# A change to a kernel

A Trainium2 kernel in Tile for eight cores. Each change is traced through the code before it is run; then its result is given, and at the end why.

## The inputs

From the reference program:

~~~python
kernel_name = 'mk_decoder_postln_d1_seqx_r4_689a29'
~~~

The reference program's inputs, by name, type and shape, before any split over the cores:

~~~text
x: bfloat16 [8, 256, 512]
fside_S2_0: bfloat16 [256]
ctx_2048: bfloat16 [8, 256, 512]
L0_attn_q1_w: bfloat16 [512, 512]
L0_attn_k1_w: bfloat16 [512, 512]
L0_attn_q2_w: bfloat16 [512, 512]
L0_attn_k2_w: bfloat16 [512, 512]
L0_attn_v_w: bfloat16 [512, 512]
L0_attn_o_w: bfloat16 [512, 512]
L0_attn_lambda_param: bfloat16 [16]
L0_xattn_k: bfloat16 [32, 512]
L0_ffn_w1: bfloat16 [1365, 512]
L0_ffn_w3: bfloat16 [1365, 512]
L0_ffn_w2: bfloat16 [512, 1365]
~~~

## The kernel

This version passes the check below.

~~~python
import math
import concourse.bass as bass
import concourse.tile as tile
from concourse import mybir
BF = mybir.dt.bfloat16
F32 = mybir.dt.float32
ACT = mybir.ActivationFunctionType
ALU = mybir.AluOpType
AX = mybir.AxisListType
P = 128
GROUPS = [list(range(8))]
HID = 1365
HS = 684
HP = 2 * HS
CH = 114
NCH = 12
W1O, W3O, W2O = 0, HS, 2 * HS
FF = 2 * HS + NCH * 64
MAGIC = 192.0
def input_shard_spec():
    ax = ("core_a", "core_b", "hbm")
    return {
        "x": (ax, None, None),
        "ctx_2048": (ax, None, None),
        "L0_ffn_w1": (None, ("core_a", "core_b")),
        "L0_ffn_w3": (None, ("core_a", "core_b")),
        "L0_ffn_w2": (ax, None),
    }
def kernel(tc, ins, outs):
    nc = tc.nc
    out = outs[0]
    x_d, ctx_d = ins["x"], ins["ctx_2048"]
    skip_d, lam_d, kc_d = ins["fside_S2_0"], ins["L0_attn_lambda_param"], ins["L0_xattn_k"]
    w1_d, w3_d, w2_d = ins["L0_ffn_w1"], ins["L0_ffn_w3"], ins["L0_ffn_w2"]
    WN = ["q1", "k1", "q2", "k2", "v", "o"]
    w_d = {n: ins["L0_attn_%s_w" % n] for n in WN}
    scale = 1.0 / math.sqrt(32.0)
    def rev(ap):
        st = [list(q) for q in ap.ap]
        return bass.AP(ap.tensor, ap.offset + (st[-1][1] - 1) * st[-1][0], st[:-1] + [[-st[-1][0], st[-1][1]]])
    import contextlib
    with contextlib.ExitStack() as es:
        cp = es.enter_context(tc.sbuf_pool(name="const", bufs=1))
        wk = es.enter_context(tc.sbuf_pool(name="work", bufs=2))
        b8 = es.enter_context(tc.sbuf_pool(name="big8", bufs=3))
        psS = es.enter_context(tc.psum_pool(name="psS", bufs=3))
        psM = es.enter_context(tc.psum_pool(name="psM", bufs=2))
        dp = es.enter_context(tc.tile_pool(name="dram", bufs=1, space=bass.MemoryType.DRAM))
        wz = cp.tile([P, 512], BF, name="wz")
        nc.vector.memset(wz[:], 0.0)
        ident = cp.tile([P, P], BF, name="ident")
        nc.gpsimd.affine_select(out=ident[:], in_=wz[:, 0:P], compare_op=ALU.not_equal, fill=1.0, base=0,
                                pattern=[[-1, P]], channel_multiplier=1)
        warm = psM.tile([P, 512], F32, name="psm")
        for i in range(10):
            nc.tensor.matmul(warm[:], lhsT=wz[:, 0:P], rhs=wz[:], start=True, stop=True)
        x_sb = cp.tile([P, 2, 512], BF, name="x_sb")
        nc.sync.dma_start(out=x_sb[:], in_=x_d[0].rearrange("(t p) d -> p t d", p=P))
        wn = {}
        for g in range(3):
            t = b8.tile([P, 2, 4, 512], BF, name="wn%d" % g, tag="big8")
            for j in range(2):
                n = WN[2 * g + j]
                wn[n] = t[:, j]
                nc.sync.dma_start(out=t[:, j], in_=w_d[n].rearrange("(c p) d -> p c d", p=P))
        pid = nc.sync.partition_id()
        w13s = []
        half = pid % 2
        for w, nm in ((w1_d, "w1s"), (w3_d, "w3s")):
            t = cp.tile([CH, 6, P], BF, name=nm)
            nc.gpsimd.memset(t[96:CH, 5, :], 0.0)
            nc.sync.dma_start(
                out=t[:, 0:5, :], in_=w[bass.ds(half * HS, 5 * CH), :].rearrange("(c p) d -> p c d", p=CH)
            )
            nc.sync.dma_start(out=t[0:CH - 3, 5, :], in_=w[bass.ds(half * HS + 5 * CH, CH - 3), :])
            nc.sync.dma_start(out=t[CH - 3:CH, 5, :], in_=w[HS - 3:HS, :], cond=half < 1)
            w13s.append(t)
        w1s, w3s = w13s
        w2s = cp.tile([64, HP], BF, name="w2s")
        nc.vector.memset(w2s[:, HID:HP], 0.0)
        nc.sync.dma_start(out=w2s[:, 0:HID], in_=w2_d[:, :])
        ctx_sb = cp.tile([P, 2, 512], BF, name="ctx_sb")
        nc.sync.dma_start(out=ctx_sb[:], in_=ctx_d[0].rearrange("(t p) d -> p t d", p=P))
        skip_sb = cp.tile([P, 2], BF, name="skip_sb")
        with nc.allow_non_contiguous_dma(reason="256 values"):
            nc.sync.dma_start(out=skip_sb[:], in_=skip_d.rearrange("(t p) -> p t", p=P))
        lam_sb = cp.tile([P, 16], BF, name="lam_sb")
        nc.sync.dma_start(out=lam_sb[:], in_=bass.AP(lam_d, 0, [[0, P], [1, 16]]))
        ksb = cp.tile([32, 512], BF, name="ksb")
        nc.sync.dma_start(out=ksb[:], in_=kc_d[:, :])
        krev = cp.tile([32, 640], BF, name="krev")
        nc.gpsimd.memset(krev[:, 512:640], 0.0)
        nc.gpsimd.tensor_copy(out=krev[:, 0:512], in_=rev(ksb[:]))
        kpad = dp.tile([32, 640], BF, name="kpad")
        nc.sync.dma_start(out=kpad[:], in_=krev[:])
        G = cp.tile([P, 32, 512], BF, name="G")
        x1rep = cp.tile([P, 16, 512], BF, name="x1rep")
        def load_g(g):
            kp = kpad[:]
            nc.sync.dma_start(
                out=G[:, 8 * g:8 * g + 8, :],
                in_=bass.AP(kp.tensor, kp.offset + 8 * g * 640, [[1, P], [640, 8], [1, 512]]),
            )
        load_g(0)
        load_g(1)
        for h2 in range(2):
            for j in range(8):
                nc.sync.dma_start(
                    out=x1rep[64 * h2 + 8 * j:64 * h2 + 8 * j + 8, :, :],
                    in_=bass.AP(ctx_d, 8 * h2 * 512, [[512, 8], [16 * 512, 16], [1, 512]]),
                )
        load_g(2)
        load_g(3)
        ones = cp.tile([P, P], BF, name="ones")
        nc.vector.memset(ones[:], 1.0)
        onesf = cp.tile([P, P], F32, name="onesf")
        nc.vector.memset(onesf[:], 1.0)
        Bs = cp.tile([P, 16], BF, name="Bs")
        nc.gpsimd.affine_select(out=Bs[:], in_=ones[:, 0:16], compare_op=ALU.is_ge, fill=0.0, base=0,
                                pattern=[[-8, 16]], channel_multiplier=1)
        nc.gpsimd.affine_select(out=Bs[:], in_=Bs[:], compare_op=ALU.is_ge, fill=0.0, base=7,
                                pattern=[[8, 16]], channel_multiplier=-1)
        Sel = cp.tile([P, 8, P], BF, name="Sel")
        nc.vector.memset(Sel[:], 0.0)
        for pp in range(8):
            nc.vector.tensor_copy(out=Sel[:, pp, 16 * pp:16 * pp + 16], in_=Bs[:])
        BD = cp.tile([P, 16, 8], BF, name="BD")
        nc.vector.tensor_copy(out=BD[:], in_=Bs[:].unsqueeze(2).to_broadcast([P, 16, 8]))
        mhalf = cp.tile([P, 1], F32, name="mhalf")
        nc.vector.memset(mhalf[:], -0.5)
        negm = []
        for i in range(2):
            t = cp.tile([P, 2, P], BF, name="negm%d" % i)
            nc.vector.memset(t[:], 0.0)
            negm.append(t)
        def tr(o, i):
            k = i.shape[0]
            nc.tensor.transpose(o, i, ident[:k, :k])
        xT = cp.tile([P, 4, 256], BF, name="xT")
        ps = psM.tile([P, 4, 256], BF, name="psm")
        for t in range(2):
            for c in range(4):
                tr(ps[:, c, t * P:(t + 1) * P], x_sb[:, t, c * P:(c + 1) * P])
        nc.vector.tensor_copy(out=xT[:], in_=ps[:])
        evq = [0]
        def evac(o, i):
            evq[0] += 1
            if evq[0] % 2:
                nc.vector.tensor_copy(out=o, in_=i)
            else:
                nc.scalar.copy(out=o, in_=i)
        wT = {}
        def transpose_w(n):
            wT[n] = wk.tile([P, 4, 512], BF, name="wT_" + n, tag="wT", bufs=3)
            ps = psS.tile([P, 4, 512], BF, name="pss")
            for dc in range(4):
                for ec in range(4):
                    tr(ps[:, dc, ec * P:(ec + 1) * P], wn[n][:, ec, dc * P:(dc + 1) * P])
                if dc % 2:
                    evac(wT[n][:, dc - 1:dc + 1, :], ps[:, dc - 1:dc + 1, :])
        qk = {}
        for n in WN[:4]:
            transpose_w(n)
            qk[n] = cp.tile([P, 4, 256], BF, name="p_" + n)
            ps = psS.tile([P, 4, 256], F32, name="pss")
            for ec in range(4):
                for dc in range(4):
                    nc.tensor.matmul(ps[:, ec, :], lhsT=wT[n][:, dc, ec * P:(ec + 1) * P], rhs=xT[:, dc, :],
                                     start=(dc == 0), stop=(dc == 3))
                if ec % 2:
                    evac(qk[n][:, ec - 1:ec + 1, :], ps[:, ec - 1:ec + 1, :])
        transpose_w("v")
        va = cp.tile([P, 2, 16, 33], BF, name="va")
        nc.vector.memset(va[:, :, :, 32:33], 1.0)
        ps = psS.tile([P, 2, 512], F32, name="pss")
        for t in range(2):
            for dc in range(4):
                nc.tensor.matmul(ps[:, t, :], lhsT=xT[:, dc, t * P:(t + 1) * P], rhs=wT["v"][:, dc, :],
                                 start=(dc == 0), stop=(dc == 3))
            evac(va[:, t, :, 0:32], ps[:, t, :].rearrange("p (h e) -> p h e", h=16))
        sums = cp.tile([P, 4], F32, name="sums")
        nc.vector.memset(sums[:], 0.0)
        junk = wk.tile([P, NCH * P], BF, name="junk", tag="gT")
        for i, (t, n, f) in enumerate(((w1s, CH, 768), (w3s, CH, 768), (w2s, 64, HP))):
            src = t[:].rearrange("p c d -> p (c d)") if i < 2 else t[:]
            nc.scalar.activation(out=junk[:n, :f], in_=src, func=ACT.Abs, accum_out=sums[:n, i:i + 1])
        psx = psM.tile([1, 4], F32, name="psm")
        nc.tensor.matmul(psx[:], lhsT=onesf[:, 0:1], rhs=sums[:], start=True, stop=True)
        s_own = cp.tile([1, 4], F32, name="s_own")
        nc.vector.tensor_copy(out=s_own[:], in_=psx[:])
        s_all = cp.tile([1, 8, 4], F32, name="s_all")
        with tc.collective(replica_groups=GROUPS, shared_outs=[s_all[:]], sems=1, stream="s") as cc:
            inc = cc.remote_dma_broadcast_einops(s_all[:], s_own[:], remote_sem=cc.sems[0], repeat="R p f -> S p R f")
            cc.wait_inc(cc.sems[0], inc, acquire=[s_all[:]])
        s_red = cp.tile([1, 4], F32, name="s_red")
        nc.vector.tensor_reduce(out=s_red[:], in_=s_all[:].rearrange("p r f -> p f r"), axis=AX.X, op=ALU.add)
        psx = psM.tile([P, 4], F32, name="psm")
        nc.tensor.matmul(psx[:], lhsT=onesf[0:1, :], rhs=s_red[:], start=True, stop=True)
        sc = cp.tile([P, 4], F32, name="sc")
        nc.vector.tensor_scalar(out=sc[:], in0=psx[:], scalar1=1.0 / (HID * 512), scalar2=None, op0=ALU.mult)
        rsc = cp.tile([P, 4], F32, name="rsc")
        nc.vector.reciprocal(out=rsc[:, 0:3], in_=sc[:, 0:3])
        s23 = cp.tile([P, 1], F32, name="s23")
        nc.vector.tensor_tensor(out=s23[:], in0=sc[:, 1:2], in1=sc[:, 2:3], op=ALU.mult)
        for i, (t, n) in enumerate(((w1s, CH), (w3s, CH), (w2s, 64))):
            v = t[:].rearrange("p c d -> p (c d)") if i < 2 else t[:]
            nc.vector.tensor_scalar(out=v, in0=v, scalar1=rsc[:n, i:i + 1], scalar2=MAGIC, op0=ALU.mult, op1=ALU.add)
            nc.vector.tensor_scalar(out=v, in0=v, scalar1=MAGIC - 1, scalar2=MAGIC + 1, op0=ALU.max, op1=ALU.min)
        own = cp.tile([P, FF], BF, name="own")
        nc.vector.memset(own[96:P, W2O:FF], 0.0)
        for t, off in ((w1s, W1O), (w3s, W3O)):
            ps = psM.tile([P, 6, CH], BF, name="psm")
            for c in range(6):
                tr(ps[:, c, :], t[:, c, :])
            nc.vector.tensor_scalar(out=own[:, off:off + HS], in0=ps[:].rearrange("p a b -> p (a b)"),
                                    scalar1=-MAGIC, scalar2=None, op0=ALU.add)
        ps = psM.tile([CH, NCH, 64], BF, name="psm")
        for c in range(NCH):
            tr(ps[:, c, :], w2s[:, CH * c:CH * c + CH])
        nc.vector.tensor_scalar(out=own[0:CH, W2O:FF], in0=ps[:].rearrange("p a b -> p (a b)"),
                                scalar1=-MAGIC, scalar2=None, op0=ALU.add)
        fw = cp.tile([P, 8, FF], BF, name="fw")
        with tc.collective(replica_groups=GROUPS, shared_outs=[fw[:]], sems=1, stream="w") as cc:
            inc = cc.remote_dma_broadcast_einops(fw[:], own[:], remote_sem=cc.sems[0], repeat="R p f -> S p R f")
            cc.wait_inc(cc.sems[0], inc, acquire=[fw[:]])
        transpose_w("o")
        x2e = cp.tile([P, 2, 4, P, 8], BF, name="x2e")
        ps = psM.tile([P, 2, 4, P], BF, name="psm")
        for t in range(2):
            for c in range(4):
                tr(ps[:, t, c, :], ctx_sb[:, t, c * P:(c + 1) * P])
        cT = cp.tile([P, 2, 4, P], BF, name="cT")
        nc.vector.tensor_copy(out=cT[:], in_=ps[:])
        for t in range(2):
            for c in range(4):
                nc.gpsimd.tensor_copy(out=x2e[:, t, c], in_=cT[:, t, c].unsqueeze(2).to_broadcast([P, P, 8]))
        ctxs = cp.tile([P, 2, 512], BF, name="ctxs")
        skf = cp.tile([P, 2], F32, name="skf")
        nc.vector.tensor_copy(out=skf[:], in_=skip_sb[:])
        for t in range(2):
            nc.vector.tensor_scalar(out=ctxs[:, t], in0=ctx_sb[:, t], scalar1=skf[:, t:t + 1], scalar2=None, op0=ALU.mult)
        def layernorm(y, o):
            st = wk.tile([P, 6], F32, name="st")
            nc.vector.bn_stats(out=st[:], in_=y)
            mv = wk.tile([P, 2], F32, name="mv")
            nc.vector.bn_aggr(out=mv[:], in_=st[:])
            rs = wk.tile([P, 1], F32, name="rs")
            ve = wk.tile([P, 1], F32, name="ve")
            nc.vector.tensor_scalar(out=ve[:], in0=mv[:, 1:2], scalar1=1e-5, scalar2=None, op0=ALU.add)
            nc.gpsimd.tensor_tensor(out=rs[:], in0=ve[:], in1=mhalf[:], op=ALU.pow)
            nc.vector.tensor_scalar(out=o, in0=y, scalar1=mv[:, 0:1], scalar2=rs[:], op0=ALU.subtract, op1=ALU.mult)
        gi = [0]
        last_exp = [None]
        x1ns, x2ns = {}, {}
        def attention(t):
            tq = slice(t * P, (t + 1) * P)
            att = wk.tile([P, 512], BF, name="att")
            for ec in range(4):
                nm = negm[gi[0] % 2]
                gi[0] += 1
                for i0 in (0, 2):
                    s1 = psS.tile([P, 2, 2, 256], F32, name="pss")
                    for a in range(2):
                        for i in (i0, i0 + 1):
                            rg = slice(32 * i, 32 * i + 32)
                            nc.tensor.matmul(s1[:, i - i0, a, :], lhsT=qk["q%d" % (a + 1)][rg, ec, tq],
                                             rhs=qk["k%d" % (a + 1)][rg, ec, :], start=True, stop=True)
                    nc.vector.tensor_reduce(out=nm[:].rearrange("p a (i z) -> p i a z", z=32)[:, i0:i0 + 2, :, 0],
                                            in_=s1[:], axis=AX.X, op=ALU.max, negate=True)
                pst = psM.tile([P, 2, P], BF, name="psm")
                for a in range(2):
                    tr(pst[:, a, :], nm[:, a, :])
                nmT = wk.tile([P, 2, P], BF, name="nmT")
                nc.vector.tensor_copy(out=nmT[:], in_=pst[:])
                av = psM.tile([P, 2, 4, 33], F32, name="psm")
                for i0 in (0, 2):
                    s2 = psS.tile([P, 2, 2, 2, P], F32, name="pss")
                    for a in range(2):
                        for kc in range(2):
                            for i in (i0, i0 + 1):
                                rg = slice(32 * i, 32 * i + 32)
                                nc.tensor.matmul(s2[:, i - i0, a, kc, :],
                                                 lhsT=qk["k%d" % (a + 1)][rg, ec, kc * P:(kc + 1) * P],
                                                 rhs=qk["q%d" % (a + 1)][rg, ec, tq], start=True, stop=False)
                            for i in (i0, i0 + 1):
                                nc.tensor.matmul(s2[:, i - i0, a, kc, :], lhsT=ones[32 * i:32 * i + 1, :],
                                                 rhs=nmT[32 * i:32 * i + 1, a, :], start=False, stop=True)
                    pT = wk.tile([P, 2, 2, 2, P], BF, name="pT")
                    last_exp[0] = nc.scalar.activation(out=pT[:], in_=s2[:], func=ACT.Exp, scale=scale)
                    for i in (i0, i0 + 1):
                        for a in range(2):
                            for kc in range(2):
                                nc.tensor.matmul(av[:, a, i, :], lhsT=pT[:, i - i0, a, kc, :],
                                                 rhs=va[:, kc, 4 * ec + i, :], start=(kc == 0), stop=(kc == 1))
                rc = wk.tile([P, 2, 4], F32, name="rc")
                nc.vector.reciprocal(out=rc[:], in_=av[:, :, :, 32])
                nc.vector.tensor_tensor(out=rc[:, 1], in0=rc[:, 1], in1=lam_sb[:, 4 * ec:4 * ec + 4], op=ALU.mult)
                tm = wk.tile([P, 2, 4, 32], F32, name="tm")
                nc.vector.tensor_tensor(out=tm[:], in0=av[:, :, :, 0:32],
                                        in1=rc[:].unsqueeze(3).to_broadcast([P, 2, 4, 32]), op=ALU.mult)
                nc.vector.tensor_tensor(out=att[:, ec * P:(ec + 1) * P].rearrange("p (i e) -> p i e", i=4),
                                        in0=tm[:, 0], in1=tm[:, 1], op=ALU.subtract)
            pst = psM.tile([P, 4, P], BF, name="psm")
            for c in range(4):
                tr(pst[:, c, :], att[:, c * P:(c + 1) * P])
            aT = wk.tile([P, 4, P], BF, name="aT")
            nc.scalar.copy(out=aT[:], in_=pst[:])
            po = psM.tile([P, 512], F32, name="psm")
            nc.tensor.matmul(po[:], lhsT=ident[:], rhs=x_sb[:, t], start=True, stop=False)
            for c in range(4):
                nc.tensor.matmul(po[:], lhsT=aT[:, c, :], rhs=wT["o"][:, c, :], start=False, stop=(c == 3))
            x1ns[t] = wk.tile([P, 512], BF, name="x1n")
            layernorm(po[:], x1ns[t][:])
        def convolution(t):
            x1n = x1ns[t]
            pst = psM.tile([P, 4, P], BF, name="psm")
            for c in range(4):
                tr(pst[:, c, :], x1n[:, c * P:(c + 1) * P])
            vT = wk.tile([P, 4, P], BF, name="vT", tag="aT")
            nc.vector.tensor_copy(out=vT[:], in_=pst[:])
            for c in range(4):
                kv = x2e[:, t, c].rearrange("p (h j) i -> p h j i", h=16)
                nc.vector.tensor_tensor(
                    out=kv, in0=kv,
                    in1=vT[:, c].rearrange("p (h i) -> p h i", h=16).unsqueeze(2).to_broadcast([P, 16, 8, 8]),
                    op=ALU.mult)
            xv = wk.tile([P, 512], BF, name="xv")
            nc.vector.tensor_tensor(out=xv[:], in0=x1n[:], in1=ctxs[:, t], op=ALU.mult)
            pc = psM.tile([P, 512], F32, name="psm")
            nc.tensor.matmul(pc[:], lhsT=BD[:].rearrange("p a b -> p (a b)"), rhs=xv[:], start=True, stop=True)
            zs = wk.tile([P, 512], BF, name="zs")
            nc.vector.tensor_tensor(out=zs[:], in0=pc[:], in1=ctx_sb[:, t], op=ALU.mult)
            for p2 in range(4):
                yc = psS.tile([P, 2, 512], F32, name="pss")
                for u in range(2):
                    for mc in range(4):
                        for h2 in range(2):
                            hl = 4 * p2 + 2 * u + h2
                            nc.tensor.matmul(yc[64 * h2:64 * h2 + 64, u, 0:512 - mc * P],
                                             lhsT=x2e[:, t, mc, 8 * hl:8 * hl + 8, :].rearrange("p j i -> p (j i)"),
                                             rhs=G[:, 16 * t + hl, mc * P:512], start=(mc == 0), stop=(mc == 3))
                ys = wk.tile([P, 2, 512], BF, name="ys")
                nc.scalar.copy(out=ys[:], in_=rev(yc[:]))
                xr = x1rep[:, 8 * t + 2 * p2:8 * t + 2 * p2 + 2]
                nc.vector.tensor_tensor(out=xr, in0=ys[:], in1=xr, op=ALU.mult)
            pz = psM.tile([P, 512], F32, name="psm")
            nc.tensor.matmul(pz[:], lhsT=ident[:], rhs=zs[:], start=True, stop=False)
            nc.tensor.matmul(pz[:], lhsT=ident[:], rhs=x1n[:], start=False, stop=False)
            for pp in range(8):
                nc.tensor.matmul(pz[:], lhsT=Sel[:, pp, :], rhs=x1rep[:, 8 * t + pp], start=False, stop=(pp == 7))
            x2ns[t] = wk.tile([P, 512], BF, name="x2n")
            layernorm(pz[:], x2ns[t][:])
        def ffn(t):
            x2n = x2ns[t]
            pst = psM.tile([P, 4, P], BF, name="psm")
            for c in range(4):
                tr(pst[:, c, :], x2n[:, c * P:(c + 1) * P])
            x2T = wk.tile([P, 4, P], BF, name="x2T", tag="aT")
            nc.vector.tensor_copy(out=x2T[:], in_=pst[:])
            gT = wk.tile([P, NCH, P], BF, name="gT", tag="gT")
            for j0 in range(0, NCH, 4):
                hh = psS.tile([P, 2, 4, P], F32, name="pss")
                for u, off in enumerate((W1O, W3O)):
                    for j in range(j0, j0 + 4):
                        for c in range(4):
                            o = off + CH * (j % 6)
                            nc.tensor.matmul(hh[:, u, j - j0, :], lhsT=fw[:, 2 * c + j // 6, o:o + P], rhs=x2T[:, c, :],
                                             start=(c == 0), stop=(c == 3))
                sg = wk.tile([P, 4, P], BF, name="sg")
                with tc.issue_after(last_exp[0].ins):
                    nc.scalar.activation(out=sg[:], in_=hh[:, 0], func=ACT.Silu, scale=sc[:, 0:1])
                nc.vector.scalar_tensor_tensor(out=gT[:, j0:j0 + 4], in0=hh[:, 1], scalar=s23[:], in1=sg[:],
                                               op0=ALU.mult, op1=ALU.mult)
            pf = psM.tile([P, 512], F32, name="psm")
            nc.tensor.matmul(pf[:], lhsT=ident[:], rhs=x2n[:], start=True, stop=False)
            for j in range(NCH):
                nc.tensor.matmul(pf[:], lhsT=gT[0:CH, j, :], rhs=fw[0:CH, :, W2O + 64 * j:W2O + 64 * j + 64],
                                 start=False, stop=(j == NCH - 1))
            fin = wk.tile([P, 512], BF, name="fin")
            layernorm(pf[:], fin[:])
            allo = b8.tile([P, 8, 512], BF, name="allo", tag="big8")
            with tc.collective(replica_groups=GROUPS, shared_outs=[allo[:]], sems=1, stream="o%d" % t) as cc:
                inc = cc.remote_dma_broadcast_einops(allo[:], fin[:], remote_sem=cc.sems[0], repeat="R p f -> S p R f")
                cc.wait_inc(cc.sems[0], inc, acquire=[allo[:]])
            nc.sync.dma_start(out=out[:, t * P:(t + 1) * P, :].rearrange("r p l -> p r l"), in_=allo[:])
        attention(0)
        convolution(0)
        attention(1)
        convolution(1)
        ffn(0)
        ffn(1)
~~~

## The check

Each version is built for the chip and then run in the instruction-level simulator with its race detector on. The run must end, and the outputs must be finite and agree with the reference within bounds. A version can fail by a data race, a semaphore race, a deadlock, NaN or inf, wrong values, a read of memory that it has not written, or a refusal by the build. The simulator fills memory that was never written with NaN and refuses most reads of bytes that still belong to an earlier tile. Tile gives a tile its slot at its first write; tiles of one tag take their slots in the order in which the code first writes them, while other ready work may be reordered; a deadlock over slots is found when the kernel is built.

## Change 1, to the kernel above

~~~diff
--- before.py
+++ after.py
@@ -60,9 +60,12 @@
         for g in range(3):
             t = b8.tile([P, 2, 4, 512], BF, name="wn%d" % g, tag="big8")
             for j in range(2):
-                n = WN[2 * g + j]
-                wn[n] = t[:, j]
-                nc.sync.dma_start(out=t[:, j], in_=w_d[n].rearrange("(c p) d -> p c d", p=P))
+                wn[WN[2 * g + j]] = t[:, j]
+        for lo, hi in ((0, 1), (1, 4)):
+            for n in WN[:5]:
+                eng = nc.scalar if n in ("q2", "k2") else nc.sync
+                eng.dma_start(out=wn[n][:, lo:hi],
+                              in_=w_d[n][lo * P:hi * P, :].rearrange("(c p) d -> p c d", p=P))
         pid = nc.sync.partition_id()
         w13s = []
         half = pid % 2
@@ -79,6 +82,7 @@
         w2s = cp.tile([64, HP], BF, name="w2s")
         nc.vector.memset(w2s[:, HID:HP], 0.0)
         nc.sync.dma_start(out=w2s[:, 0:HID], in_=w2_d[:, :])
+        nc.sync.dma_start(out=wn["o"], in_=w_d["o"].rearrange("(c p) d -> p c d", p=P))
         ctx_sb = cp.tile([P, 2, 512], BF, name="ctx_sb")
         nc.sync.dma_start(out=ctx_sb[:], in_=ctx_d[0].rearrange("(t p) d -> p t d", p=P))
         skip_sb = cp.tile([P, 2], BF, name="skip_sb")
@@ -129,8 +133,8 @@
         mhalf = cp.tile([P, 1], F32, name="mhalf")
         nc.vector.memset(mhalf[:], -0.5)
         negm = []
-        for i in range(2):
-            t = cp.tile([P, 2, P], BF, name="negm%d" % i)
+        for i in range(3):
+            t = cp.tile([P, P], BF, name="negm%d" % i)
             nc.vector.memset(t[:], 0.0)
             negm.append(t)
         def tr(o, i):
@@ -142,103 +146,115 @@
             for c in range(4):
                 tr(ps[:, c, t * P:(t + 1) * P], x_sb[:, t, c * P:(c + 1) * P])
         nc.vector.tensor_copy(out=xT[:], in_=ps[:])
-        evq = [0]
-        def evac(o, i):
-            evq[0] += 1
-            if evq[0] % 2:
-                nc.vector.tensor_copy(out=o, in_=i)
-            else:
-                nc.scalar.copy(out=o, in_=i)
-        wT = {}
-        def transpose_w(n):
-            wT[n] = wk.tile([P, 4, 512], BF, name="wT_" + n, tag="wT", bufs=3)
-            ps = psS.tile([P, 4, 512], BF, name="pss")
-            for dc in range(4):
-                for ec in range(4):
-                    tr(ps[:, dc, ec * P:(ec + 1) * P], wn[n][:, ec, dc * P:(dc + 1) * P])
-                if dc % 2:
-                    evac(wT[n][:, dc - 1:dc + 1, :], ps[:, dc - 1:dc + 1, :])
-        qk = {}
-        for n in WN[:4]:
-            transpose_w(n)
-            qk[n] = cp.tile([P, 4, 256], BF, name="p_" + n)
-            ps = psS.tile([P, 4, 256], F32, name="pss")
-            for ec in range(4):
-                for dc in range(4):
-                    nc.tensor.matmul(ps[:, ec, :], lhsT=wT[n][:, dc, ec * P:(ec + 1) * P], rhs=xT[:, dc, :],
-                                     start=(dc == 0), stop=(dc == 3))
-                if ec % 2:
-                    evac(qk[n][:, ec - 1:ec + 1, :], ps[:, ec - 1:ec + 1, :])
-        transpose_w("v")
+        qk = {n: cp.tile([P, 4, 256], BF, name="p_" + n) for n in WN[:4]}
         va = cp.tile([P, 2, 16, 33], BF, name="va")
         nc.vector.memset(va[:, :, :, 32:33], 1.0)
-        ps = psS.tile([P, 2, 512], F32, name="pss")
-        for t in range(2):
-            for dc in range(4):
-                nc.tensor.matmul(ps[:, t, :], lhsT=xT[:, dc, t * P:(t + 1) * P], rhs=wT["v"][:, dc, :],
-                                 start=(dc == 0), stop=(dc == 3))
-            evac(va[:, t, :, 0:32], ps[:, t, :].rearrange("p (h e) -> p h e", h=16))
+        def project(names, ec):
+            ps = psM.tile([P, 2, 4, P], BF, name="psm")
+            for j, n in enumerate(names):
+                for dc in range(4):
+                    tr(ps[:, j, dc, :], wn[n][:, ec, dc * P:(dc + 1) * P])
+            k = len(names)
+            w = wk.tile([P, 2, 4, P], BF, name="wTc", bufs=3)
+            nc.vector.tensor_copy(out=w[:, 0:k], in_=ps[:, 0:k])
+            yield
+            pp = psM.tile([P, 2, 256], F32, name="psm")
+            if names == ("v",):
+                for t in range(2):
+                    for dc in range(4):
+                        nc.tensor.matmul(pp[:, 0, t * P:(t + 1) * P], lhsT=xT[:, dc, t * P:(t + 1) * P],
+                                         rhs=w[:, 0, dc, :], start=(dc == 0), stop=(dc == 3))
+                nc.scalar.copy(out=va[:, :, 4 * ec:4 * ec + 4, 0:32],
+                               in_=pp[:, 0].rearrange("p (t h e) -> p t h e", t=2, h=4))
+            else:
+                for j in range(2):
+                    for dc in range(4):
+                        nc.tensor.matmul(pp[:, j, :], lhsT=w[:, j, dc, :], rhs=xT[:, dc, :],
+                                         start=(dc == 0), stop=(dc == 3))
+                for j, n in enumerate(names):
+                    nc.scalar.copy(out=qk[n][:, ec, :], in_=pp[:, j])
+            yield
+        def projections(ec):
+            for names in (("q1", "k1"), ("q2", "k2"), ("v",)):
+                yield from project(names, ec)
+        wTo = cp.tile([P, 4, 512], BF, name="wTo")
+        def transpose_o():
+            for half in range(2):
+                ps = psM.tile([P, 2, 512], BF, name="psm")
+                for dd in range(2):
+                    dc = half * 2 + dd
+                    for ec in range(4):
+                        tr(ps[:, dd, ec * P:(ec + 1) * P], wn["o"][:, ec, dc * P:(dc + 1) * P])
+                nc.vector.tensor_copy(out=wTo[:, 2 * half:2 * half + 2, :], in_=ps[:])
+                yield
         sums = cp.tile([P, 4], F32, name="sums")
-        nc.vector.memset(sums[:], 0.0)
-        junk = wk.tile([P, NCH * P], BF, name="junk", tag="gT")
-        for i, (t, n, f) in enumerate(((w1s, CH, 768), (w3s, CH, 768), (w2s, 64, HP))):
-            src = t[:].rearrange("p c d -> p (c d)") if i < 2 else t[:]
-            nc.scalar.activation(out=junk[:n, :f], in_=src, func=ACT.Abs, accum_out=sums[:n, i:i + 1])
-        psx = psM.tile([1, 4], F32, name="psm")
-        nc.tensor.matmul(psx[:], lhsT=onesf[:, 0:1], rhs=sums[:], start=True, stop=True)
-        s_own = cp.tile([1, 4], F32, name="s_own")
-        nc.vector.tensor_copy(out=s_own[:], in_=psx[:])
-        s_all = cp.tile([1, 8, 4], F32, name="s_all")
-        with tc.collective(replica_groups=GROUPS, shared_outs=[s_all[:]], sems=1, stream="s") as cc:
-            inc = cc.remote_dma_broadcast_einops(s_all[:], s_own[:], remote_sem=cc.sems[0], repeat="R p f -> S p R f")
-            cc.wait_inc(cc.sems[0], inc, acquire=[s_all[:]])
-        s_red = cp.tile([1, 4], F32, name="s_red")
-        nc.vector.tensor_reduce(out=s_red[:], in_=s_all[:].rearrange("p r f -> p f r"), axis=AX.X, op=ALU.add)
-        psx = psM.tile([P, 4], F32, name="psm")
-        nc.tensor.matmul(psx[:], lhsT=onesf[0:1, :], rhs=s_red[:], start=True, stop=True)
         sc = cp.tile([P, 4], F32, name="sc")
-        nc.vector.tensor_scalar(out=sc[:], in0=psx[:], scalar1=1.0 / (HID * 512), scalar2=None, op0=ALU.mult)
-        rsc = cp.tile([P, 4], F32, name="rsc")
-        nc.vector.reciprocal(out=rsc[:, 0:3], in_=sc[:, 0:3])
         s23 = cp.tile([P, 1], F32, name="s23")
-        nc.vector.tensor_tensor(out=s23[:], in0=sc[:, 1:2], in1=sc[:, 2:3], op=ALU.mult)
-        for i, (t, n) in enumerate(((w1s, CH), (w3s, CH), (w2s, 64))):
-            v = t[:].rearrange("p c d -> p (c d)") if i < 2 else t[:]
-            nc.vector.tensor_scalar(out=v, in0=v, scalar1=rsc[:n, i:i + 1], scalar2=MAGIC, op0=ALU.mult, op1=ALU.add)
-            nc.vector.tensor_scalar(out=v, in0=v, scalar1=MAGIC - 1, scalar2=MAGIC + 1, op0=ALU.max, op1=ALU.min)
         own = cp.tile([P, FF], BF, name="own")
-        nc.vector.memset(own[96:P, W2O:FF], 0.0)
-        for t, off in ((w1s, W1O), (w3s, W3O)):
-            ps = psM.tile([P, 6, CH], BF, name="psm")
-            for c in range(6):
-                tr(ps[:, c, :], t[:, c, :])
-            nc.vector.tensor_scalar(out=own[:, off:off + HS], in0=ps[:].rearrange("p a b -> p (a b)"),
+        fw = cp.tile([P, 8, FF], BF, name="fw")
+        def ffn_weights():
+            nc.vector.memset(sums[:], 0.0)
+            junk = wk.tile([P, NCH * P], BF, name="junk", tag="gT")
+            for i, (t, n, f) in enumerate(((w1s, CH, 768), (w3s, CH, 768), (w2s, 64, HP))):
+                src = t[:].rearrange("p c d -> p (c d)") if i < 2 else t[:]
+                nc.scalar.activation(out=junk[:n, :f], in_=src, func=ACT.Abs, accum_out=sums[:n, i:i + 1])
+            yield
+            psx = psM.tile([1, 4], F32, name="psm")
+            nc.tensor.matmul(psx[:], lhsT=onesf[:, 0:1], rhs=sums[:], start=True, stop=True)
+            s_own = cp.tile([1, 4], F32, name="s_own")
+            nc.vector.tensor_copy(out=s_own[:], in_=psx[:])
+            s_all = cp.tile([1, 8, 4], F32, name="s_all")
+            with tc.collective(replica_groups=GROUPS, shared_outs=[s_all[:]], sems=1, stream="s") as cc:
+                inc = cc.remote_dma_broadcast_einops(s_all[:], s_own[:], remote_sem=cc.sems[0], repeat="R p f -> S p R f")
+                cc.wait_inc(cc.sems[0], inc, acquire=[s_all[:]])
+            s_red = cp.tile([1, 4], F32, name="s_red")
+            nc.vector.tensor_reduce(out=s_red[:], in_=s_all[:].rearrange("p r f -> p f r"), axis=AX.X, op=ALU.add)
+            yield
+            psx = psM.tile([P, 4], F32, name="psm")
+            nc.tensor.matmul(psx[:], lhsT=onesf[0:1, :], rhs=s_red[:], start=True, stop=True)
+            nc.vector.tensor_scalar(out=sc[:], in0=psx[:], scalar1=1.0 / (HID * 512), scalar2=None, op0=ALU.mult)
+            rsc = cp.tile([P, 4], F32, name="rsc")
+            nc.vector.reciprocal(out=rsc[:, 0:3], in_=sc[:, 0:3])
+            nc.vector.tensor_tensor(out=s23[:], in0=sc[:, 1:2], in1=sc[:, 2:3], op=ALU.mult)
+            for i, (t, n) in enumerate(((w1s, CH), (w3s, CH), (w2s, 64))):
+                v = t[:].rearrange("p c d -> p (c d)") if i < 2 else t[:]
+                nc.vector.tensor_scalar(out=v, in0=v, scalar1=rsc[:n, i:i + 1], scalar2=MAGIC, op0=ALU.mult, op1=ALU.add)
+                nc.vector.tensor_scalar(out=v, in0=v, scalar1=MAGIC - 1, scalar2=MAGIC + 1, op0=ALU.max, op1=ALU.min)
+            yield
+            nc.vector.memset(own[96:P, W2O:FF], 0.0)
+            yield
+            for t, off in ((w1s, W1O), (w3s, W3O)):
+                ps = psM.tile([P, 6, CH], BF, name="psm")
+                for c in range(6):
+                    tr(ps[:, c, :], t[:, c, :])
+                nc.vector.tensor_scalar(out=own[:, off:off + HS], in0=ps[:].rearrange("p a b -> p (a b)"),
+                                        scalar1=-MAGIC, scalar2=None, op0=ALU.add)
+            ps = psM.tile([CH, NCH, 64], BF, name="psm")
+            for c in range(NCH):
+                tr(ps[:, c, :], w2s[:, CH * c:CH * c + CH])
+            nc.vector.tensor_scalar(out=own[0:CH, W2O:FF], in0=ps[:].rearrange("p a b -> p (a b)"),
                                     scalar1=-MAGIC, scalar2=None, op0=ALU.add)
-        ps = psM.tile([CH, NCH, 64], BF, name="psm")
-        for c in range(NCH):
-            tr(ps[:, c, :], w2s[:, CH * c:CH * c + CH])
-        nc.vector.tensor_scalar(out=own[0:CH, W2O:FF], in0=ps[:].rearrange("p a b -> p (a b)"),
-                                scalar1=-MAGIC, scalar2=None, op0=ALU.add)
-        fw = cp.tile([P, 8, FF], BF, name="fw")
-        with tc.collective(replica_groups=GROUPS, shared_outs=[fw[:]], sems=1, stream="w") as cc:
-            inc = cc.remote_dma_broadcast_einops(fw[:], own[:], remote_sem=cc.sems[0], repeat="R p f -> S p R f")
-            cc.wait_inc(cc.sems[0], inc, acquire=[fw[:]])
-        transpose_w("o")
+            with tc.collective(replica_groups=GROUPS, shared_outs=[fw[:]], sems=1, stream="w") as cc:
+                inc = cc.remote_dma_broadcast_einops(fw[:], own[:], remote_sem=cc.sems[0], repeat="R p f -> S p R f")
+                cc.wait_inc(cc.sems[0], inc, acquire=[fw[:]])
+            yield
         x2e = cp.tile([P, 2, 4, P, 8], BF, name="x2e")
-        ps = psM.tile([P, 2, 4, P], BF, name="psm")
-        for t in range(2):
-            for c in range(4):
-                tr(ps[:, t, c, :], ctx_sb[:, t, c * P:(c + 1) * P])
-        cT = cp.tile([P, 2, 4, P], BF, name="cT")
-        nc.vector.tensor_copy(out=cT[:], in_=ps[:])
-        for t in range(2):
-            for c in range(4):
-                nc.gpsimd.tensor_copy(out=x2e[:, t, c], in_=cT[:, t, c].unsqueeze(2).to_broadcast([P, P, 8]))
         ctxs = cp.tile([P, 2, 512], BF, name="ctxs")
-        skf = cp.tile([P, 2], F32, name="skf")
-        nc.vector.tensor_copy(out=skf[:], in_=skip_sb[:])
-        for t in range(2):
-            nc.vector.tensor_scalar(out=ctxs[:, t], in0=ctx_sb[:, t], scalar1=skf[:, t:t + 1], scalar2=None, op0=ALU.mult)
+        def ctx_layouts():
+            ps = psM.tile([P, 2, 4, P], BF, name="psm")
+            for t in range(2):
+                for c in range(4):
+                    tr(ps[:, t, c, :], ctx_sb[:, t, c * P:(c + 1) * P])
+            cT = cp.tile([P, 2, 4, P], BF, name="cT")
+            nc.vector.tensor_copy(out=cT[:], in_=ps[:])
+            for t in range(2):
+                for c in range(4):
+                    nc.gpsimd.tensor_copy(out=x2e[:, t, c], in_=cT[:, t, c].unsqueeze(2).to_broadcast([P, P, 8]))
+            skf = cp.tile([P, 2], F32, name="skf")
+            nc.vector.tensor_copy(out=skf[:], in_=skip_sb[:])
+            for t in range(2):
+                nc.vector.tensor_scalar(out=ctxs[:, t], in0=ctx_sb[:, t], scalar1=skf[:, t:t + 1], scalar2=None, op0=ALU.mult)
+            yield
         def layernorm(y, o):
             st = wk.tile([P, 6], F32, name="st")
             nc.vector.bn_stats(out=st[:], in_=y)
@@ -249,57 +265,63 @@
             nc.vector.tensor_scalar(out=ve[:], in0=mv[:, 1:2], scalar1=1e-5, scalar2=None, op0=ALU.add)
             nc.gpsimd.tensor_tensor(out=rs[:], in0=ve[:], in1=mhalf[:], op=ALU.pow)
             nc.vector.tensor_scalar(out=o, in0=y, scalar1=mv[:, 0:1], scalar2=rs[:], op0=ALU.subtract, op1=ALU.mult)
-        gi = [0]
         last_exp = [None]
-        x1ns, x2ns = {}, {}
-        def attention(t):
-            tq = slice(t * P, (t + 1) * P)
-            att = wk.tile([P, 512], BF, name="att")
-            for ec in range(4):
-                nm = negm[gi[0] % 2]
-                gi[0] += 1
-                for i0 in (0, 2):
-                    s1 = psS.tile([P, 2, 2, 256], F32, name="pss")
-                    for a in range(2):
-                        for i in (i0, i0 + 1):
-                            rg = slice(32 * i, 32 * i + 32)
-                            nc.tensor.matmul(s1[:, i - i0, a, :], lhsT=qk["q%d" % (a + 1)][rg, ec, tq],
-                                             rhs=qk["k%d" % (a + 1)][rg, ec, :], start=True, stop=True)
-                    nc.vector.tensor_reduce(out=nm[:].rearrange("p a (i z) -> p i a z", z=32)[:, i0:i0 + 2, :, 0],
-                                            in_=s1[:], axis=AX.X, op=ALU.max, negate=True)
-                pst = psM.tile([P, 2, P], BF, name="psm")
+        x1ns, x2ns, atts = {}, {}, {}
+        for t in range(2):
+            atts[t] = wk.tile([P, 512], BF, name="att")
+        class Pair:
+            def __init__(self, k, ec, t, i0):
+                self.k, self.ec, self.t, self.i0 = k, ec, t, i0
+                self.tq = slice(t * P, (t + 1) * P)
+            def scores(self):
+                s1 = psS.tile([P, 2, 2, 256], F32, name="pss")
                 for a in range(2):
-                    tr(pst[:, a, :], nm[:, a, :])
-                nmT = wk.tile([P, 2, P], BF, name="nmT")
-                nc.vector.tensor_copy(out=nmT[:], in_=pst[:])
-                av = psM.tile([P, 2, 4, 33], F32, name="psm")
-                for i0 in (0, 2):
-                    s2 = psS.tile([P, 2, 2, 2, P], F32, name="pss")
+                    for i in range(2):
+                        rg = slice(32 * (self.i0 + i), 32 * (self.i0 + i) + 32)
+                        nc.tensor.matmul(s1[:, i, a, :], lhsT=qk["q%d" % (a + 1)][rg, self.ec, self.tq],
+                                         rhs=qk["k%d" % (a + 1)][rg, self.ec, :], start=True, stop=True)
+                self.nm = negm[self.k % 3]
+                nc.vector.tensor_reduce(out=self.nm[:].rearrange("p (i a z) -> p i a z", i=2, a=2)[:, :, :, 0],
+                                        in_=s1[:], axis=AX.X, op=ALU.max, negate=True)
+            def maxes(self):
+                pst = psM.tile([P, P], BF, name="psm")
+                tr(pst[:], self.nm[:])
+                self.nmT = wk.tile([P, P], BF, name="nmT")
+                nc.scalar.copy(out=self.nmT[:], in_=pst[:])
+            def probs(self):
+                s2 = psS.tile([P, 2, 2, 2, P], F32, name="pss")
+                for a in range(2):
+                    for kc in range(2):
+                        for i in range(2):
+                            rg = slice(32 * (self.i0 + i), 32 * (self.i0 + i) + 32)
+                            nc.tensor.matmul(s2[:, i, a, kc, :],
+                                             lhsT=qk["k%d" % (a + 1)][rg, self.ec, kc * P:(kc + 1) * P],
+                                             rhs=qk["q%d" % (a + 1)][rg, self.ec, self.tq], start=True, stop=False)
+                        for i in range(2):
+                            r = 32 * (2 * i + a)
+                            nc.tensor.matmul(s2[:, i, a, kc, :], lhsT=ones[r:r + 1, :],
+                                             rhs=self.nmT[r:r + 1, :], start=False, stop=True)
+                self.pT = wk.tile([P, 2, 2, 2, P], BF, name="pT")
+                last_exp[0] = nc.scalar.activation(out=self.pT[:], in_=s2[:], func=ACT.Exp, scale=scale)
+            def values(self):
+                av = psM.tile([P, 2, 2, 33], F32, name="psm")
+                h0 = 4 * self.ec + self.i0
+                for i in range(2):
                     for a in range(2):
                         for kc in range(2):
-                            for i in (i0, i0 + 1):
-                                rg = slice(32 * i, 32 * i + 32)
-                                nc.tensor.matmul(s2[:, i - i0, a, kc, :],
-                                                 lhsT=qk["k%d" % (a + 1)][rg, ec, kc * P:(kc + 1) * P],
-                                                 rhs=qk["q%d" % (a + 1)][rg, ec, tq], start=True, stop=False)
-                            for i in (i0, i0 + 1):
-                                nc.tensor.matmul(s2[:, i - i0, a, kc, :], lhsT=ones[32 * i:32 * i + 1, :],
-                                                 rhs=nmT[32 * i:32 * i + 1, a, :], start=False, stop=True)
-                    pT = wk.tile([P, 2, 2, 2, P], BF, name="pT")
-                    last_exp[0] = nc.scalar.activation(out=pT[:], in_=s2[:], func=ACT.Exp, scale=scale)
-                    for i in (i0, i0 + 1):
-                        for a in range(2):
-                            for kc in range(2):
-                                nc.tensor.matmul(av[:, a, i, :], lhsT=pT[:, i - i0, a, kc, :],
-                                                 rhs=va[:, kc, 4 * ec + i, :], start=(kc == 0), stop=(kc == 1))
-                rc = wk.tile([P, 2, 4], F32, name="rc")
+                            nc.tensor.matmul(av[:, a, i, :], lhsT=self.pT[:, i, a, kc, :],
+                                             rhs=va[:, kc, h0 + i, :], start=(kc == 0), stop=(kc == 1))
+                rc = wk.tile([P, 2, 2], F32, name="rc")
                 nc.vector.reciprocal(out=rc[:], in_=av[:, :, :, 32])
-                nc.vector.tensor_tensor(out=rc[:, 1], in0=rc[:, 1], in1=lam_sb[:, 4 * ec:4 * ec + 4], op=ALU.mult)
-                tm = wk.tile([P, 2, 4, 32], F32, name="tm")
+                tm = wk.tile([P, 2, 2, 32], F32, name="tm", bufs=3)
                 nc.vector.tensor_tensor(out=tm[:], in0=av[:, :, :, 0:32],
-                                        in1=rc[:].unsqueeze(3).to_broadcast([P, 2, 4, 32]), op=ALU.mult)
-                nc.vector.tensor_tensor(out=att[:, ec * P:(ec + 1) * P].rearrange("p (i e) -> p i e", i=4),
+                                        in1=rc[:].unsqueeze(3).to_broadcast([P, 2, 2, 32]), op=ALU.mult)
+                nc.gpsimd.tensor_tensor(out=tm[:, 1], in0=tm[:, 1],
+                                        in1=lam_sb[:, h0:h0 + 2].unsqueeze(2).to_broadcast([P, 2, 32]), op=ALU.mult)
+                nc.gpsimd.tensor_tensor(out=atts[self.t][:, h0 * 32:h0 * 32 + 64].rearrange("p (i e) -> p i e", i=2),
                                         in0=tm[:, 0], in1=tm[:, 1], op=ALU.subtract)
+        def out_project(t):
+            att = atts[t]
             pst = psM.tile([P, 4, P], BF, name="psm")
             for c in range(4):
                 tr(pst[:, c, :], att[:, c * P:(c + 1) * P])
@@ -308,7 +330,7 @@
             po = psM.tile([P, 512], F32, name="psm")
             nc.tensor.matmul(po[:], lhsT=ident[:], rhs=x_sb[:, t], start=True, stop=False)
             for c in range(4):
-                nc.tensor.matmul(po[:], lhsT=aT[:, c, :], rhs=wT["o"][:, c, :], start=False, stop=(c == 3))
+                nc.tensor.matmul(po[:], lhsT=aT[:, c, :], rhs=wTo[:, c, :], start=False, stop=(c == 3))
             x1ns[t] = wk.tile([P, 512], BF, name="x1n")
             layernorm(po[:], x1ns[t][:])
         def convolution(t):
@@ -383,9 +405,31 @@
                 inc = cc.remote_dma_broadcast_einops(allo[:], fin[:], remote_sem=cc.sems[0], repeat="R p f -> S p R f")
                 cc.wait_inc(cc.sems[0], inc, acquire=[allo[:]])
             nc.sync.dma_start(out=out[:, t * P:(t + 1) * P, :].rearrange("r p l -> p r l"), in_=allo[:])
-        attention(0)
+        import itertools
+        units = [Pair(k, ec, t, i0)
+                 for k, (ec, t, i0) in enumerate(itertools.product(range(4), range(2), (0, 2)))]
+        filler = itertools.chain(projections(1), projections(2), ctx_layouts(), projections(3),
+                                 ffn_weights(), transpose_o())
+        for _ in projections(0):
+            pass
+        per = [2, 2, 2, 2, 2, 2, 2, 2, 2, 2, 2, 2, 2, 2, 2, 2, 2, 2, 2]
+        for k in range(len(units) + 3):
+            if k < len(units):
+                units[k].scores()
+            if 3 <= k:
+                units[k - 3].values()
+            for _ in range(per[k]):
+                next(filler, None)
+            if 1 <= k <= len(units):
+                units[k - 1].maxes()
+            if 2 <= k <= len(units) + 1:
+                units[k - 2].probs()
+            if k == len(units) + 1:
+                for _ in filler:
+                    pass
+                out_project(0)
+        out_project(1)
         convolution(0)
-        attention(1)
         convolution(1)
         ffn(0)
         ffn(1)
~~~

### Trace

1. Hunks in order.
 - Weight loads: `wn` tiles (tag `big8`) are filled per name in slices `lo:hi`, with `q2` and `k2` on `nc.scalar`; `wn["o"]` is loaded later.
 - `negm`: three `[P, P]` tiles instead of two `[P, 2, P]`.
 - Projections become generators: `project` with tag `wTc` (bufs 3) and two psM tiles; `transpose_o` fills `wTo`.
 - `ffn_weights` and `ctx_layouts` are wrapped as generators.
 - Attention becomes `Pair` with `scores`, `maxes`, `probs`, `values`; tiles `nmT` `[P, P]`, `pT`, `av` `[P, 2, 2, 33]`, `rc`, `tm` (bufs 3), and `atts`. The lambda product and the subtract go to GpSimd.
 - The driver runs 16 units with filler work, then `out_project`, convolutions and FFNs.

2. Weight loads. `(0, 1)` gives `[P, 1, 512]` and `(1, 4)` gives `[P, 3, 512]` from 384 rows. Together they cover c = 0..3. Five names are loaded this way; `o` has its own load into `t[:, 1]` of the third tile. All six halves are written before the transposes that read them. The two HWDGE queues write disjoint bytes, and Tile supplies the waits. The three tiles fill the three `big8` slots, and `allo` comes only after their last readers.

3. Projection indices. `ps[:, j, dc, :]` is the transpose of rows block `ec`, columns block `dc`, that is [d, e]. For q and k, `lhsT=w[:, j, dc, :]`, `rhs=xT[:, dc, :]` gives [e, 256 tokens] for `qk[n][:, ec, :]`. For v, `pp[:, 0, t*P:...]` gives [token, 128 e], split `t=2, h=4` and e = 32, into heads `4*ec..4*ec+3`. With `("v",)`, k = 1, so only `w[:, 0]` is written and only that is read. Names and shapes agree.

4. PSUM space. psS tiles are 2*2*256*4 = 4096 bytes, two banks, three slots: 6 banks. psM tiles reach 2048 bytes (`pp`: 2*256*4), two slots: 2 banks. The total is the full 8 and no tile grows it. In SBUF, `wT` (3 * 4096) gives way to `wTo` 4096 plus `wTc` 3 * 2048, so space shrinks.

5. Is each filler item produced before its reader? `projections(ec)` yields 6 times. Two pulls per trip: trip k ends with 2k+2 pulls. Items 1..6 (ec 1) end at k = 2, and unit 4 first needs them. Items 7..12 (ec 2) end at k = 5, needed at k = 8. Item 13 is `ctx_layouts`; items 14..19 (ec 3) end at k = 9, needed at k = 12. `ffn_weights` takes 20..24 and `transpose_o` 25..26, so `wTo` is complete at k = 12, before `out_project(0)` at k = 17. Order holds.

6. Pipeline slots. At trip k = 3: `scores(3)`, `values(0)`, `maxes(2)`, `probs(1)`. `pT` of unit 1 exists from... units 0 and 1 must be checked: `probs(0)` ran at trip 2, `values(0)` at trip 3 before `probs(1)`, so two `pT` slots suffice. `nmT`: `maxes(2)` takes the slot of unit 0, whose reader `probs(0)` precedes it. `negm[k % 3]`: `scores(3)` rewrites tile 0, already read by `maxes(0)` at trip 1. At the end, `values(13)` (last t = 0 unit) runs at trip 16 and `out_project(0)` at 17; `values(15)` runs at trip 18, before `out_project(1)`. No slot cycle shows.

7. New GpSimd work. `tm`, `lam_sb` and `atts` are all SBUF, so the PSUM ban is not met. `tm[:, 1]` is multiplied in place with `lam_sb[:, h0:h0 + 2]` broadcast to 32, matching `[P, 2, 32]`. Multiplying after normalising gives the same product as scaling `rc[:, 1]`.

8. Max layout. `nm` viewed as `p (i a z)` puts (i, a) at column 32*(2i+a); `s1` is indexed [i, a]. After `tr`, row 32*(2i+a) holds it, and `r = 32 * (2 * i + a)` reads that row. Values agree.

9. Do matmuls into one bank still come from one row tile? `s2` is `[P, 2, 2, 2, P]` F32; one i covers 2*2*128*4 = 2048 bytes, exactly a bank. Formerly both the key product and the max product used rows `32*i`, so bank i-i0 was always written from row tile 32*i. Now the key product uses `32 * (self.i0 + i)` while the max product uses `32 * (2 * i + a)`.

10. By hand, unit 0 (i0 = 0), a = 0, kc = 0: bank 0 from row tile 0, bank 1 from 32, then bank 0 from 0, bank 1 from 64. Bank 1 already has two row tiles, 32 and 64. Unit 1 (i0 = 2), a = 0: bank 0 from 64, bank 1 from 96, bank 0 from 0, bank 1 from 64. The third writes the same columns of bank 0 as the first, from tile 0 while tile 64 is in use. With a = 1 the max tiles are 32 and 96. Last unit 15 has i0 = 2 and repeats this.

11. Does anything order them? The Trainium skill's TensorE page says matmuls in distinct row groups run concurrently, starting about 4 ns apart. Its PSUM page says different row tiles cannot access one bank at the same time, that software must synchronise them, and that this raises a collision or wrong sums. Program order on TensorE starts and ends matmuls in order but leaves them overlapping. Only one matmul, on another row tile, stands between the pair: in unit 1 it is tile 96, which does not hold back tile 0. Tile gives two TensorE instructions queue order only, and `probs` contains no wait between them. The suspicion stands.

12. Other row-tile users. `s1[:, i, a, :]` takes 2*256*4 = 2048 bytes per i, from row tile `i0 + i` alone: one tile per bank. `av` uses K = 128, all rows. Slot reuse between `s1` and `s2` passes through the reduce or the Exp, so those writes are separated.

13. Weighing. Slots, filler order and indices close. The open fault is in `probs`: two row tiles write one PSUM bank × quadrant with nothing ordering them, in every unit, from unit 0 on. It would be met there as a PSUM bank conflict, before any wrong value shows. The remaining uncertainty is whether the detector follows row tiles within TensorE.

Verdict before the run: it fails with a data race (chance of passing: 29 in 100).

### Result

The version failed with a data race.

~~~text
concourse.bass_interp.WorkerRaceCondition: Worker process crashed during simulation: 1 (exit code 1), 2 (exit code 1), 3 (exit code 1), 4 (exit code 1), 5 (exit code 1), 6 (exit code 1), 7 (exit code 1), 8 (exit code 1)
Worker 1 raised bass_rust.PsumBankConflict: PSUM bank conflict (core 0): PE WRITE(pss_396) and the earlier PE WRITE(pss_396) both use PSUM bank 1, partitions 0-31, and nothing orders them: the earlier instruction is PE instruction #242 and engine PE is only synchronized with PE instructions through #230. PSUM collision: two Tensor Engine matmuls from different row tiles (stationary operands at SBUF partitions 64 and 32, tiling mode 32x128) write the same PSUM bank quadrant (partitions 0-127 and 0-127) without ordering. The PE array runs different row tiles of one tiling mode concurrently; on t [cut]
Prior Instruction I-400 :  PE Matmult out=[dt.float32@pss_396_set+512:[[1024, 128], [1, 128]]] in=[dt.bfloat16@nmT_367_set+8192:[[128, 1], [1, 128]], dt.bfloat16@ones_194_set+8192:[[128, 1], [1, 128]]] start_tensor_calc=False stop_tensor_calc=True tile_size=(32, 128) tile_position=(64, 0) ldweights=False  layer=timed_kernel
Current Instruction I-402 :  PE Matmult out=[dt.float32@pss_396_set+640:[[1024, 128], [1, 128]]] in=[dt.bfloat16@p_q1_232_set+32768:[[1024, 32], [1, 128]], dt.bfloat16@p_k1_233_set+32896:[[1024, 32], [1, 128]]] start_tensor_calc=True stop_tensor_calc=False tile_size=(32, 128) tile_position=(32, 0) ldweights=False  layer=timed_kernel
Prior Instruction Traceback:
File "kernel.py", line 426, in kernel
units[k - 2].probs()
File "kernel.py", line 302, in probs
nc.tensor.matmul(s2[:, i, a, kc, :], lhsT=ones[r:r + 1, :],
~~~

## Trying a fix

Steps 9 to 11 found it. Prior I-400 is the a = 0 max product, i = 1, row tile 64; I-402 is the key product, kc = 1, row tile 32. Both write bank 1 of `pss_396`. The message is cut. Both products need row tile `32 * (i0 + i)`.

~~~diff
--- before.py
+++ after.py
@@ -133,4 +133,9 @@
         mhalf = cp.tile([P, 1], F32, name="mhalf")
         nc.vector.memset(mhalf[:], -0.5)
+        mcol = cp.tile([P, 2], BF, name="mcol")
+        nc.vector.tensor_reduce(out=mcol[:], in_=ident[:].rearrange("p (q z) -> p z q", z=32)[:, 0:2, :],
+                                axis=AX.X, op=ALU.max)
+        msel = cp.tile([P, 2, P], BF, name="msel")
+        nc.vector.tensor_copy(out=msel[:], in_=mcol[:].unsqueeze(2).to_broadcast([P, 2, P]))
         negm = []
         for i in range(3):
@@ -282,5 +287,5 @@
                                          rhs=qk["k%d" % (a + 1)][rg, self.ec, :], start=True, stop=True)
                 self.nm = negm[self.k % 3]
-                nc.vector.tensor_reduce(out=self.nm[:].rearrange("p (i a z) -> p i a z", i=2, a=2)[:, :, :, 0],
+                nc.vector.tensor_reduce(out=self.nm[:].rearrange("p (i z) -> p i z", z=32)[:, self.i0:self.i0 + 2, 0:2],
                                         in_=s1[:], axis=AX.X, op=ALU.max, negate=True)
             def maxes(self):
@@ -299,7 +304,7 @@
                                              rhs=qk["q%d" % (a + 1)][rg, self.ec, self.tq], start=True, stop=False)
                         for i in range(2):
-                            r = 32 * (2 * i + a)
-                            nc.tensor.matmul(s2[:, i, a, kc, :], lhsT=ones[r:r + 1, :],
-                                             rhs=self.nmT[r:r + 1, :], start=False, stop=True)
+                            r = 32 * (self.i0 + i)
+                            nc.tensor.matmul(s2[:, i, a, kc, :], lhsT=msel[r:r + 2, a, :],
+                                             rhs=self.nmT[r:r + 2, :], start=False, stop=True)
                 self.pT = wk.tile([P, 2, 2, 2, P], BF, name="pT")
                 last_exp[0] = nc.scalar.activation(out=self.pT[:], in_=s2[:], func=ACT.Exp, scale=scale)
~~~

Rows r and r + 1 of `nmT` now hold the maxima for a = 0 and 1, and `msel` picks one with weights 1 and 0, so each bank sees only row tile `32 * (i0 + i)`. The single `[P, P]` transpose stays. Both rows are freshly written and finite. `msel` adds 512 bytes and `mcol` a few more per partition. The remaining risk is a second fault after unit 0 in the filler schedule, or a build refusal of the strided reduce; both look small. Chance of passing: 82 in 100.

The patched version passed the check.

The run confirms that the patched version ends with no bank conflict and with values within bounds; it was not run on a chip. The patch cures the fault: in `probs` each bank of `s2` is written from one row tile, and no order is added. It keeps the single `[P, P]` transpose, at the cost of two small constant tiles. Restoring the `[P, 2, P]` maxima would also mend it, but undoes part of the change.

## Why change 1 failed

The deciding rule is on the Trainium skill's PSUM page: different row tiles may not write one bank at once, and software must order them. Before the change `ones[32 * i:32 * i + 1, :]` took the maximum from the key product's own row tile, so queue order was enough.

The fault is expected on trn2 silicon too: that page measured error 1004 at four or more columns per matmul, and these write 128 (not run on a chip).

The trace in hindsight. The forecast before the run of the change was right. Steps 9 and 10 decided it: step 9 set `32 * (self.i0 + i)` against `32 * (2 * i + a)` within one bank, and step 10 found row tiles 32 and 64 on bank 1 in unit 0. Step 11 worked the argument on a unit 1 pair, a key product and then the maximum's product on the same columns; the reported pair is a maximum's product and then the next `kc`'s key product on other columns of the bank, likewise with one matmul between. Why the key product two matmuls before the reported earlier one, on the same columns, was not reported is not shown. The result settles the doubt left in step 13: the detector does follow row tiles within TensorE. The patched version passed, so no second fault showed.

To carry over. When a change moves the operand rows of small-K matmuls, list for each PSUM bank the start partition of every matmul that writes it; two different row tiles of one tiling mode in one bank and quadrant need a wait or an explicit drain between them, since TensorE queue order is not enough.
